# A change to a kernel

A Trainium2 kernel in raw Bass. Each change is traced through the code before it is run; then its result is given, and at the end why.

## The inputs

From the reference program:

~~~python
kernel_name = 'mk_prb_d2_jaxref_r4_83c490'
~~~

The reference program's inputs, by name, type and shape:

~~~text
L0_attn_x: float32 [32, 512, 256]
L0_attn_Wqkv: float32 [768, 256]
L0_attn_bqkv: float32 [768]
L0_attn_Wout: float32 [256, 256]
L0_attn_bout: float32 [256]
L0_ffn_weight: float32 [256, 256]
L0_ffn_aux_weight1: float32 [256, 256]
L0_ffn_aux_weight2: float32 [256, 256]
L0_ffn_bias: float32 [256]
L1_attn_W_x: float32 [256, 96]
L1_attn_W_dt: float32 [64, 256]
L1_attn_b_dt: float32 [256]
L1_attn_A_log: float32 [256, 16]
L1_attn_D: float32 [256]
L1_attn_W_out: float32 [256, 256]
L1_attn_b_out: float32 [256]
L1_ffn_enc_w: float32 [256, 512]
L1_ffn_enc_b: float32 [512]
L1_ffn_s2c_w: float32 [512, 64]
L1_ffn_s2c_b: float32 [64]
L1_ffn_r_w1: float32 [64, 64]
L1_ffn_r_b1: float32 [64]
L1_ffn_r_w2: float32 [64, 8]
L1_ffn_r_b2: float32 [8]
L1_ffn_e_w1: float32 [8, 64, 256]
L1_ffn_e_b1: float32 [8, 256]
L1_ffn_e_w2: float32 [8, 256, 64]
L1_ffn_e_b2: float32 [8, 64]
L1_ffn_c2s_w: float32 [64, 512]
L1_ffn_c2s_b: float32 [512]
L1_ffn_dec_w: float32 [512, 256]
L1_ffn_dec_b: float32 [256]
L1_ffn_ln_g: float32 [256]
L1_ffn_ln_b: float32 [256]
~~~

## The kernel

This version passes the check below. Parts that the changes do not touch are left out, as marked.

~~~python
from contextlib import ExitStack
import concourse.bass as bass
from concourse import mybir
def layered_kernel(nc, x_in, w, out):
    F32 = mybir.dt.float32
    BF16 = mybir.dt.bfloat16
    ALU = mybir.AluOpType
    ACT = mybir.ActivationFunctionType
    AX = mybir.AxisListType
    B, L, D = x_in.shape
    P = 128
    T = L // P
    KC = D // P
    H, WINDOW = 16, 64
    DH = D // H
    HH = P // DH
    G = 4
    KW = P + WINDOW
    NEG = -1e30
    N_STATES = w["L1_attn_A_log"].shape[1]
    RANK = w["L1_attn_W_dt"].shape[0]
    XD = RANK + 2 * N_STATES
    HID = w["L1_ffn_enc_w"].shape[1]
    MH = HID // P
    E, MD, EH = w["L1_ffn_e_w1"].shape
    EK = EH // P
    Q = 4
    NQ = N_STATES // Q
    LN_EPS = 1e-5
    SCAN_EPS = 1e-12
    UNITS = [(hf, a, t) for hf in range(KC) for a in range(HH // G) for t in range(T)]
    SCANS = [(c, q) for c in range(T) for q in range(NQ)]
    NU, NS = len(UNITS), len(SCANS)
    ctx = ExitStack()
    with ctx:
        def sb(name, shape, dt=F32):
            return ctx.enter_context(nc.sbuf_tensor(name, shape, dt))
        ident = sb("ident", [P, P])
        ident16 = sb("ident16", [P, P], BF16)
        ones = sb("ones", [P, P])
        ones16 = sb("ones16", [P, P], BF16)
        upto = sb("upto", [P, P])
        after = sb("after", [P, P])
# ... lines 44 to 64 left out
        decay = sb("decay", [P, N_STATES, D])
# ... lines 66 to 78 left out
        qT = sb("qT", [P, KC, L])
        kT = sb("kT", [P, KC, WINDOW + L])
        vh = sb("vh", [P, T, H, 2 * DH])
        th = sb("th", [P, T, D])
        pr = [sb(f"pr{i}", [P, G, 2 * P]) for i in range(2)]
        prT = [sb(f"prT{i}", [P, G, 2, P]) for i in range(2)]
        aT = sb("aT", [P, KC, L])
        x1 = sb("x1", [P, T, D])
        big = sb("big", [P, 8 * 1024])
        qm = big[:, :].rearrange("p (h l) -> p h l", h=HH * KC)
        tmp = [big[:, 1024 * i:1024 * (i + 1)].rearrange("p (q d) -> p q d", q=Q) for i in range(8)]
        e_t, ee_t, f_t, x_t = tmp[0:2], tmp[2:4], tmp[4:6], tmp[6:8]
        stat = sb("stat", [P, T, 6])
        mv = sb("mv", [P, T, 2])
        rstd = sb("rstd", [P, T])
# ... lines 94 to 97 left out
        bc = sb("bc", [P, T, 2 * N_STATES])
        z = sb("z", [P, T, D])
        az = sb("az", [P, T, D])
        delta, gg = az, z
        dsum = sb("dsum", [P, 2, D])
        tail = sb("tail", [P, T, D])
        fsum = sb("fsum", [P, NQ, Q * D])
        ysum = sb("ysum", [P, T, D])
# ... lines 106 to 117 left out
        ps = [ctx.enter_context(nc.psum_tensor(f"ps{i}", [P, 1024], F32)) for i in range(4)]
        s_slot = [(2, 0, 1)[u % 3] for u in range(NU)]
        W_LOADS = 76
        C_ALL = 33
        WT_ALL = 82
        PER = {}
        def sem(name, per):
            s = ctx.enter_context(nc.semaphore(name))
            PER[id(s)] = per
            return s
# ... lines 128 to 131 left out
        wt = sem("wt", 0)
        x_in_s = sem("x_loaded", 16)
        stored = sem("stored", 16)
        passed = sem("passed", 0)
# ... lines 136 to 139 left out
        xn_s = [sem(f"xnorm{i}", T) for i in range(2)]
# ... lines 141 to 149 left out
        th_s = sem("th", 1)
# ... lines 151 to 167 left out
        bc_s = sem("bc", 1)
# ... lines 169 to 175 left out
        yu = sem("yu", 1)
        tail_ps = sem("tail_ps", 1)
        tail_s = sem("tail", 1)
        et = sem("et", NS)
        ee1 = sem("e", NS)
        ee2 = sem("e_eps", NS)
        f_s = sem("f", NS * Q)
        rc_s = sem("rc", NS)
        sc_ps = sem("scan_ps", NS)
        xx = sem("xx", NS * Q)
        fs = sem("fsum", NQ * (T - 1))
        ya = sem("yadd", NS * 3)
        yT_ps = sem("yT_ps", 1)
        yT_s = sem("yT", 1)
        y1_ps = sem("y1_ps", 1)
# ... lines 191 to 215 left out
        x_v = x_in.rearrange("b (t p) d -> b p t d", p=P)
# ... lines 217 to 227 left out
        nsel = big[0:N_STATES, 20 * D:20 * D + N_STATES * P].rearrange("p (n m) -> p n m", n=N_STATES)
        br = fsum[:, :, :].rearrange("p a b -> p (a b)")[:, 0:7 * 512].rearrange("p (k c) -> p k c", k=7)
        ROWS = (0, 32, 64)
        @block.sync
        def _(sp):
            def col(v):
                return v.rearrange("(m p) -> p m", p=P)
            def row(v):
                return v.rearrange("(a n) -> a n", a=1)
            sp.wait_ge(const, 7)
            loads = [
                (wqkv_n, w["L0_attn_Wqkv"].rearrange("(m p) c -> p m c", p=P)),
# ... lines 240 to 277 left out
            with nc.allow_non_contiguous_dma("small vectors, once"):
                for dst, src in loads:
                    sp.dma_start(dst, src).then_inc(w_in, 16)
            assert len(loads) == W_LOADS
            sp.sem_inc(stored, 16)
            sp.dma_start(xb[:, :, :], x_v[0]).then_inc(x_in_s, 16)
            with sp.Fori(0, B - 1) as it:
                def n(s, k):
                    return it * PER[id(s)] + k
                nxt = x_v[bass.ds(it + 1, 1)].rearrange("o p t d -> p (o t) d")
                dst = o_v[bass.ds(it, 1)].rearrange("o p t d -> p (o t) d")
                sp.wait_ge(xn_s[0], n(xn_s[0], T))
                sp.wait_ge(xth, n(xth, 1))
                sp.dma_start(xb[:, :, :], nxt).then_inc(x_in_s, 16)
                sp.wait_ge(out_s, n(out_s, T))
                sp.dma_start(dst, ob[:, :, :]).then_inc(stored, 16)
            sp.wait_ge(out_s, B * T)
            sp.dma_start(o_v[B - 1], ob[:, :, :]).then_inc(stored, 16)
            sp.wait_ge(stored, 16 * (B + 1))
        @block.gpsimd
        def _(pool):
            def keep(t, pattern, base, mult, fill, last=const):
                pool.affine_select(out=t, in_=t, compare_op=ALU.is_ge, fill=fill, base=base,
                                   pattern=pattern, channel_multiplier=mult).then_inc(cdone, 1)
            for t in (wr1[:, :], we1[:, :, :], wc2s[:, :], br, kT[:, :, :], vh[:, :, :, :], ob[:, 0:2, :]):
                pool.memset(t, 0.0).then_inc(const, 1)
# ... lines 304 to 328 left out
            keep(mask0[:, :, :], [[0, 2], [1, KW]], -WINDOW, 0, NEG)
            pool.wait_ge(w_in, 16 * W_LOADS)
            pool.wait_ge(wt, WT_ALL)
            with pool.Fori(0, B) as it:
                def n(s, k):
                    return it * PER[id(s)] + k
                def norm(i, eps):
                    pool.wait_ge(aggr[i], n(aggr[i], T))
                    pool.tensor_tensor(rstd[:, :], mv[:, :, 1], eps[:, :], ALU.add).then_inc(var[i], 1)
                    pool.wait_ge(var[i], n(var[i], 1))
                    pool.tensor_tensor(rstd[:, :], rstd[:, :], mhalf[:, :], ALU.pow).then_inc(rstd_s[i], 1)
                norm(0, eps1)
                for hf in range(KC):
                    for a in range(HH // G):
                        pool.wait_ge(q_s, n(q_s, hf + 1))
                        pool.tensor_tensor(qm[:, hf * HH + a * G:hf * HH + (a + 1) * G, :],
                                           qT[:, hf:hf + 1, :].to_broadcast([P, G, L]),
                                           headsel[:, a * G:(a + 1) * G].unsqueeze(2).to_broadcast([P, G, L]),
                                           ALU.mult).then_inc(qm_s, 1)
                for u, (hf, a, t) in enumerate(UNITS):
                    pool.wait_ge(prc_s, n(prc_s, u + 1))
                    p = pr[u % 2][:, :, WINDOW:2 * P]
                    pool.tensor_tensor(p, p, prc[:, u % 2, :].unsqueeze(2).to_broadcast([P, G, KW]),
                                       ALU.mult).then_inc(pn, 1)
                pool.wait_ge(th_s, n(th_s, 1))
                pool.tensor_tensor(x1[:, :, :], xb[:, :, :], th[:, :, :], ALU.add).then_inc(xth, 1)
                norm(1, eps1)
                pool.wait_ge(xn_s[1], n(xn_s[1], T))
                pool.tensor_tensor(ysum[:, :, :], xn2[:, :, :], d_all[:, :].unsqueeze(1).to_broadcast([P, T, D]),
                                   ALU.mult).then_inc(yu, 1)
                pool.wait_ge(delta_s, n(delta_s, 1))
                pool.tensor_tensor(dsum[:, 1, :], delta[:, 2, :], delta[:, 3, :], ALU.add).then_inc(dsum_s, 1)
                pool.wait_ge(dsum_s, n(dsum_s, 1))
                pool.tensor_tensor(dsum[:, 0, :], delta[:, 1, :], dsum[:, 1, :], ALU.add).then_inc(dsum_s, 1)
                pool.tensor_tensor(gg[:, :, :], delta[:, :, :], xn2[:, :, :], ALU.mult).then_inc(g_s, 1)
                for v, (c, q) in enumerate(SCANS):
                    if c < T - 1:
                        pool.wait_ge(f_s, n(f_s, Q * (v + 1)))
                        f = f_t[v % 2].rearrange("p q d -> p (q d)")
                        if c == 0:
                            pool.sem_inc(passed, 1)
                            pool.tensor_copy(fsum[:, q, :], f).then_inc(fs, 1)
                        else:
                            pool.wait_ge(sc_ps, n(sc_ps, v + 1))
                            pool.tensor_tensor(fsum[:, q, :], fsum[:, q, :], f, ALU.add).then_inc(fs, 1)
                    X = x_t[v % 2]
                    pool.wait_ge(xx, n(xx, Q * (v + 1)))
                    pool.tensor_tensor(X[:, 0:2, :], X[:, 0:2, :], X[:, 2:4, :], ALU.add).then_inc(ya, 1)
                    pool.wait_ge(ya, n(ya, 3 * v + 1))
                    pool.tensor_tensor(X[:, 0, :], X[:, 0, :], X[:, 1, :], ALU.add).then_inc(ya, 1)
                    pool.wait_ge(ya, n(ya, 3 * v + 2))
                    pool.tensor_tensor(ysum[:, c, :], ysum[:, c, :], X[:, 0, :], ALU.add).then_inc(ya, 1)
                norm(2, eps4)
        @block.scalar
        def _(act):
            act.wait_ge(w_in, 16 * W_LOADS)
            act.activation(aexp, alog, ACT.Exp).then_inc(wt, 1)
            act.mul(benc[:, :], benc[:, :], 0.5).then_inc(wt, 1)
            act.mul(bc2s[:, :], bc2s[:, :], 0.5).then_inc(wt, 1)
            act.mul(bqk[:, 0, :], bqk[:, 0, :], DH ** -0.5).then_inc(wt, 1)
            act.wait_ge(wt, WT_ALL)
            with act.Fori(0, B) as it:
                def n(s, k):
                    return it * PER[id(s)] + k
                act.wait_ge(xnT_ps[0], n(xnT_ps[0], 1))
                act.activation(xnT[:, :, :].rearrange("p k l -> p (k l)"), ps[0][:, :], ACT.Copy).then_inc(xnT_s[0], 1)
                for hf in range(KC):
                    act.wait_ge(q_ps, n(q_ps, 1))
                    act.activation(qT[:, hf, :], ps[1][:, hf * L:(hf + 1) * L], ACT.Identity, bias=bqk[:, 0, hf:hf + 1],
                                   scale=DH ** -0.5).then_inc(q_s, 1)
                for hf in range(KC):
                    act.wait_ge(k_ps, n(k_ps, 1))
                    act.activation(kT[:, hf, WINDOW:WINDOW + L], ps[2][:, hf * L:(hf + 1) * L], ACT.Identity,
                                   bias=bqk[:, 1, hf:hf + 1]).then_inc(k_s, 1)
                act.wait_ge(h_ps, n(h_ps, 1))
                act.activation(th[:, :, :].rearrange("p t d -> p (t d)"), ps[1][:, :], ACT.Tanh).then_inc(th_s, 1)
                for u, (hf, a, t) in enumerate(UNITS):
                    act.wait_ge(nmax_s, n(nmax_s, u + 1))
                    if u >= 2:
                        act.wait_ge(pT_ps, n(pT_ps, u - 1))
                    for i in range(G):
                        src = ps[s_slot[u]][:, 512 * (i // 2) + KW * (i % 2):512 * (i // 2) + KW * (i % 2) + KW]
                        act.activation(pr[u % 2][:, i, WINDOW:2 * P], src, ACT.Exp, bias=nmax[:, u % 2, i:i + 1],
                                       accum_out=psm[:, u % 2, i:i + 1]).then_inc(pexp, 1)
                act.wait_ge(pv, n(pv, NU))
                act.activation(aT[:, :, :].rearrange("p k l -> p (k l)"), ps[3][:, :], ACT.Copy).then_inc(aT_s, 1)
                act.wait_ge(xnT_ps[1], n(xnT_ps[1], 1))
                act.activation(xn2T[:, :, :].rearrange("p k l -> p (k l)"), ps[0][:, :], ACT.Copy).then_inc(xnT_s[1], 1)
                act.wait_ge(xd_ps, n(xd_ps, 1))
                act.activation(xdT[:, :], ps[1][0:XD, 0:L], ACT.Copy).then_inc(xd_s, 1)
                act.wait_ge(bc_ps, n(bc_ps, 1))
                act.activation(bc[:, :, :].rearrange("p t n -> p (t n)"), ps[1][:, 0:T * 2 * N_STATES], ACT.Copy).then_inc(bc_s, 1)
                act.preload_act_table_set("natural_log_exp_and_others")
                act.wait_ge(z_s, n(z_s, 1))
                act.activation(az[:, :, :], z[:, :, :], ACT.Abs).then_inc(az_s, 1)
                act.wait_ge(az_s, n(az_s, 1))
                act.activation(az[:, :, :], az[:, :, :], ACT.Exp, scale=-1.0).then_inc(ez_s, 1)
                act.wait_ge(ez_s, n(ez_s, 1))
                act.activation(az[:, :, :], az[:, :, :], ACT.Ln, bias=1.0).then_inc(lz_s, 1)
                act.wait_ge(tail_ps, n(tail_ps, 1))
                act.wait_ge(stored, n(stored, 16))
                act.activation(tail[:, :, :].rearrange("p t d -> p (t d)"), ps[0][:, :], ACT.Copy).then_inc(tail_s, 1)
                for v in range(NS):
                    act.wait_ge(et, n(et, v + 1))
                    act.activation(e_t[v % 2], e_t[v % 2], ACT.Exp, scale=-1.0).then_inc(ee1, 1)
                    act.wait_ge(ee1, n(ee1, v + 1))
                    if v >= 2:
                        act.wait_ge(xx, n(xx, Q * (v - 1)))
                    act.activation(ee_t[v % 2], e_t[v % 2], ACT.Ln, bias=SCAN_EPS).then_inc(ee2, 1)
                    act.wait_ge(ee2, n(ee2, v + 1))
                    act.activation(ee_t[v % 2], ee_t[v % 2], ACT.Exp, scale=-1.0).then_inc(rc_s, 1)
                act.preload_act_table_set("exp_and_others")
                act.wait_ge(yT_ps, n(yT_ps, 1))
                act.activation(yT[:, :, :].rearrange("p k l -> p (k l)"), ps[0][:, :], ACT.Copy).then_inc(yT_s, 1)
                for m in range(MH):
                    act.wait_ge(enc_ps, n(enc_ps, m // 2 + 1))
                    act.activation(hidT[:, m, :], ps[1 + m // 2][:, 512 * (m % 2):512 * (m % 2) + L], ACT.Tanh,
                                   bias=benc[:, m:m + 1], scale=0.5).then_inc(ts, 1)
                act.wait_ge(cont_ps, n(cont_ps, 1))
                act.activation(contT[:, :], ps[0][:, 0:L], ACT.Identity, bias=bs2c[:, :], scale=0.5).then_inc(cont_s, 1)
                act.wait_ge(rh_ps, n(rh_ps, 1))
                act.activation(rhT[0:MD, :], ps[0][0:MD, 512:512 + L], ACT.Relu, bias=br1[:, :]).then_inc(rh_s, 1)
                act.wait_ge(route, n(route, 2))
                act.activation(rt[:, 1, :], rt[:, 0, :], ACT.Exp).then_inc(rexp, 1)
                for e in range(E):
                    act.wait_ge(e1_ps, n(e1_ps, e + 1))
                    if e >= 2:
                        act.wait_ge(e2_ps, n(e2_ps, e - 1))
                    act.activation(eh[e % 2][:, 0, :], ps[e % 2][:, 0:L], ACT.Relu, bias=be1[:, e, 0:1]).then_inc(eha, 1)
                act.wait_ge(mT_ps, n(mT_ps, 1))
                act.activation(moeT[0:MD, :], ps[0][0:MD, 0:L], ACT.Copy).then_inc(mT_s, 1)
# ... lines 460 to 466 left out
        def _(dve):
            dve.wait_ge(w_in, 16 * W_LOADS)
            dve.wait_ge(cdone, C_ALL)
            k = 4
            dve.wait_ge(wt, k)
            def prep(i, out_ap, in_ap):
                dve.wait_ge(wt_ps, i + 1)
                dve.tensor_copy(out_ap, in_ap).then_inc(wt, 1)
            prep(0, wqkvT[:, 0, :], ps[0][:, 0:768])
            prep(1, wqkvT[:, 1, :], ps[1][:, 0:768])
# ... lines 477 to 480 left out
            prep(6, aT16, ps[2][0:N_STATES, 0:D])
            for j in range(4):
                prep(7 + j, decay[:, 4 * j:4 * j + 4, :].rearrange("p n d -> p (n d)"), ps[3 if j % 2 else 0][:, :])
            dve.wait_ge(wt_ps, 12)
            dve.scalar_tensor_tensor(out=bs2c[:, :], in0=ps[1][:, 512:513], scalar=0.5, in1=bs2c[:, :],
                                     op0=ALU.mult, op1=ALU.add).then_inc(wt, 1)
            for i in range(2):
                dve.scalar_tensor_tensor(out=br[:, BDEC, i * D:(i + 1) * D], in0=br[:, BDEC, i * D:(i + 1) * D], scalar=2.0,
                                         in1=ps[1][:, 0:D], op0=ALU.mult, op1=ALU.add).then_inc(wt, 1)
            dve.tensor_tensor(br[:, BOUT1, :], br[:, BOUT1, :], ob[:, 0:2, :].rearrange("p a d -> p (a d)"),
                              ALU.add).then_inc(wt, 1)
            k = 4 + 11 + 4
            dve.wait_ge(wt, k)
            part = [qT[:, :, :].rearrange("p k l -> p (k l)")[:, 256 * i:256 * (i + 1)].bitcast(BF16) for i in range(2)]
            for kk in range(7):
                for j, r in enumerate(ROWS):
                    dve.tensor_copy(part[0], br[:, kk, :]).then_inc(wt, 1)
                    k += 1
                    dve.wait_ge(wt, k)
                    dve.tensor_copy(biasrow[r:r + 1, kk, :], part[0][r:r + 1, :]).then_inc(wt, 1)
                    dve.tensor_tensor(br[:, kk, :], br[:, kk, :], part[0], ALU.subtract).then_inc(wt, 1)
                    k += 2
                    dve.wait_ge(wt, k)
            assert k == WT_ALL, k
            with dve.Fori(0, B) as it:
                def n(s, k):
                    return it * PER[id(s)] + k
                def norm(i, src, ready, need):
                    for t in range(T):
                        dve.wait_ge(ready, need(t))
                        dve.bn_stats(stat[:, t, :], src[:, t, :]).then_inc(stats[i], 1)
                    for t in range(T):
                        dve.wait_ge(stats[i], n(stats[i], t + 1))
                        dve.sem_inc(passed, 1)
                        dve.bn_aggr(mv[:, t, :], stat[:, t, :]).then_inc(aggr[i], 1)
                norm(0, xb, x_in_s, lambda t: n(x_in_s, 16))
                dve.wait_ge(rstd_s[0], n(rstd_s[0], 1))
                for t in range(T):
                    dve.tensor_scalar(xn[:, t, :], xb[:, t, :], mv[:, t, 0:1], rstd[:, t:t + 1], ALU.subtract,
                                      ALU.mult).then_inc(xn_s[0], 1)
                dve.wait_ge(v_ps, n(v_ps, 1))
                for par in range(2):
# ... lines 523 to 525 left out
                def row_max(u):
                    dve.wait_ge(s_ps, n(s_ps, u + 1))
                    src = ps[s_slot[u]][:, :].rearrange("p (b x) -> p b x", b=2)[:, :, 0:2 * KW]
                    dve.tensor_reduce(nmax[:, u % 2, :], src.rearrange("p b (i k) -> p b i k", i=2), AX.X, ALU.max,
                                      negate=True).then_inc(nmax_s, 1)
                row_max(0)
                row_max(1)
                for u, (hf, a, t) in enumerate(UNITS):
# ... lines 534 to 539 left out
                    w0 = 1 if t == 0 else 0
                    dve.tensor_copy(prT[u % 2][:, :, w0:2, :], src[:, :, w0:2, :]).then_inc(pT_s, 1)
                    if u + 2 < NU:
                        row_max(u + 2)
                dve.wait_ge(y0_ps, n(y0_ps, 1))
                dve.wait_ge(xth, n(xth, 1))
                dve.tensor_tensor(x1[:, :, :], x1[:, :, :], ps[0][:, :].rearrange("p (t d) -> p t d", t=T),
                                  ALU.add).then_inc(x1_s, 1)
                norm(1, x1, x1_s, lambda t: n(x1_s, 1))
                dve.wait_ge(rstd_s[1], n(rstd_s[1], 1))
                for t in range(T):
                    dve.tensor_scalar(xn2[:, t, :], x1[:, t, :], mv[:, t, 0:1], rstd[:, t:t + 1], ALU.subtract,
                                      ALU.mult).then_inc(xn_s[1], 1)
                dve.wait_ge(dt_ps, n(dt_ps, 1))
                dve.tensor_copy(z[:, :, :].rearrange("p t d -> p (t d)"), ps[2][:, :]).then_inc(z_s, 1)
                dve.wait_ge(lz_s, n(lz_s, 1))
                dve.scalar_tensor_tensor(out=delta[:, :, :], in0=z[:, :, :], scalar=0.0, in1=az[:, :, :], op0=ALU.max,
                                         op1=ALU.add).then_inc(delta_s, 1)
                def exponents(v):
                    c, q = SCANS[v]
                    if v >= 2:
                        dve.wait_ge(ee2, n(ee2, v - 1))
                    dve.tensor_tensor(e_t[v % 2], tail[:, c:c + 1, :].to_broadcast([P, Q, D]),
                                      decay[:, q * Q:(q + 1) * Q, :], ALU.mult).then_inc(et, 1)
                dve.wait_ge(tail_s, n(tail_s, 1))
                dve.wait_ge(g_s, n(g_s, 1))
                dve.wait_ge(bc_s, n(bc_s, 1))
                exponents(0)
                for v, (c, q) in enumerate(SCANS):
                    if v + 1 < NS:
                        exponents(v + 1)
                    dve.wait_ge(ee1, n(ee1, v + 1))
                    if v >= 2:
                        dve.wait_ge(sc_ps, n(sc_ps, v - 1))
                        if SCANS[v - 2][0] < T - 1:
                            dve.wait_ge(fs, n(fs, v - 1))
                    for i in range(Q):
                        s = q * Q + i
                        dve.scalar_tensor_tensor(out=f_t[v % 2][:, i, :], in0=e_t[v % 2][:, i, :],
                                                 scalar=bc[:, c, s:s + 1], in1=gg[:, c, :], op0=ALU.mult,
                                                 op1=ALU.mult).then_inc(f_s, 1)
                    dve.wait_ge(rc_s, n(rc_s, v + 1))
                    dve.wait_ge(sc_ps, n(sc_ps, v + 1))
                    if v >= 2:
                        dve.wait_ge(ya, n(ya, 3 * (v - 1)))
                    for i in range(Q):
                        s = q * Q + i
                        dve.scalar_tensor_tensor(out=x_t[v % 2][:, i, :], in0=ps[1 + v % 2][:, i * D:(i + 1) * D],
                                                 scalar=bc[:, c, N_STATES + s:N_STATES + s + 1],
                                                 in1=ee_t[v % 2][:, i, :], op0=ALU.mult, op1=ALU.mult).then_inc(xx, 1)
                dve.wait_ge(y1_ps, n(y1_ps, 1))
                dve.tensor_tensor(x1[:, :, :], x1[:, :, :], ps[3][:, :].rearrange("p (t d) -> p t d", t=T),
                                  ALU.add).then_inc(x2_s, 1)
                def step(k):
                    dve.wait_ge(route, n(route, k))
                lg = ps[0][:, 0:T * E].rearrange("p (t e) -> p t e", t=T)
                r3 = [rt[:, j, :].rearrange("p (t e) -> p t e", t=T) for j in range(8)]
                pr3 = [pair[:, j, :].rearrange("p (i e) -> p i e", e=E) for j in range(2)]
                dve.wait_ge(lg_ps, n(lg_ps, 1))
                dve.tensor_reduce(rs[:, 0, :], lg, AX.X, ALU.max).then_inc(route, 1)
                step(1)
                dve.tensor_tensor(r3[0], lg, rs[:, 0, :].unsqueeze(2).to_broadcast([P, T, E]), ALU.subtract).then_inc(route, 1)
                step(2)
                lj = r3[0].unsqueeze(2).to_broadcast([P, T, E, E])
# ... lines 604 to 650 left out
        def _(pe):
# ... lines 652 to 695 left out
            mm.then_inc(wt_ps, 1)
            pe.wait_ge(wt, WT_ALL)
            def bias(out_ap, k):
                pe.matmul(out_ap, ones16[:, :], biasrow[:, k, :], start=True, stop=False)
            def tiles(slot, lhsT, rhs, k_n, k):
                for t in range(T):
                    if t % 2 == 0:
                        bias(ps[slot][:, t * D:(t + 2) * D], k)
                    for c in range(k_n):
                        mm = pe.matmul(ps[slot][:, t * D:(t + 1) * D], lhsT[:, c, t * P:(t + 1) * P], rhs[:, c, :],
                                       start=False, stop=c == k_n - 1 and t % 2 == 1)
                return mm
            with pe.Fori(0, B) as it:
                def n(s, k):
                    return it * PER[id(s)] + k
                def turned(i, src):
                    for t in range(T):
                        pe.wait_ge(xn_s[i], n(xn_s[i], t + 1))
                        for c in range(KC):
                            mm = pe.transpose(ps[0][:, c * L + t * P:c * L + (t + 1) * P], src[:, t, c * P:(c + 1) * P],
                                              ident[:, :])
                    mm.then_inc(xnT_ps[i], 1)
                    pe.wait_ge(xnT_s[i], n(xnT_s[i], 1))
# ... lines 719 to 791 left out
                        mm = pe.matmul(ps[0][:, c * D:(c + 1) * D], ones[:, :], later, start=False, stop=True)
                mm.then_inc(tail_ps, 1)
                pe.wait_ge(bc_s, n(bc_s, 1))
                for v, (c, q) in enumerate(SCANS):
                    pe.wait_ge(f_s, n(f_s, Q * (v + 1)))
                    if v >= 2:
                        pe.wait_ge(xx, n(xx, Q * (v - 1)))
                    if c:
                        pe.wait_ge(fs, n(fs, v - NQ + 1))
                    for b in range(2):
                        o = ps[1 + v % 2][:, 512 * b:512 * (b + 1)]
                        mm = pe.matmul(o, upto[:, :], f_t[v % 2].rearrange("p q d -> p (q d)")[:, 512 * b:512 * (b + 1)],
                                       start=True, stop=c == 0)
                        if c:
                            mm = pe.matmul(o, ones[:, :], fsum[:, q, 512 * b:512 * (b + 1)], start=False, stop=True)
                    mm.then_inc(sc_ps, 1)
                pe.wait_ge(ya, n(ya, 3 * NS))
                for t in range(T):
                    for c in range(KC):
                        mm = pe.transpose(ps[0][:, c * L + t * P:c * L + (t + 1) * P], ysum[:, t, c * P:(c + 1) * P],
                                          ident[:, :])
                mm.then_inc(yT_ps, 1)
                pe.wait_ge(yT_s, n(yT_s, 1))
                tiles(3, yT, wo1, KC, BOUT1).then_inc(y1_ps, 1)
                pe.wait_ge(xx, n(xx, Q * NS))
                for m in range(MH):
                    for c in range(KC):
                        mm = pe.matmul(ps[1 + m // 2][:, 512 * (m % 2):512 * (m % 2) + L], wenc[:, c, m * P:(m + 1) * P],
# ... lines 820 to 827 left out
                pe.wait_ge(cont_s, n(cont_s, 1))
                pe.matmul(ps[0][0:MD, 512:512 + L], wr1[:, :], contT[:, :], start=True, stop=True).then_inc(rh_ps, 1)
                pe.wait_ge(rh_s, n(rh_s, 1))
                for t in range(T):
                    mm = pe.matmul(ps[0][:, t * E:(t + 1) * E], rhT[:, t * P:(t + 1) * P], wr2[:, :], start=True, stop=True)
                mm.then_inc(lg_ps, 1)
                def expert_in(e):
                    if e == 0:
                        pe.wait_ge(route, n(route, 2))
                    if e >= 2:
                        pe.wait_ge(eha, n(eha, e - 1))
                        pe.wait_ge(ehv, n(ehv, e - 1))
                    for k in range(EK):
                        mm = pe.matmul(ps[e % 2][:, 512 * k:512 * k + L], we1[:, e, k * P:(k + 1) * P], contT[:, :],
                                       start=True, stop=True)
                    mm.then_inc(e1_ps, 1)
# ... lines 844 to 871 left out
def kernel(**inputs):
# ... lines 873 to 878 left out
    for name in inputs:
        a = _np.ascontiguousarray(inputs[name])
        arrays[f"in_{name}_dram"] = a
        args[name] = nc.dram_tensor(f"in_{name}_dram", a.shape, _mybir.dt.from_np(a.dtype), kind="ExternalInput").ap()
    x = args.pop("L0_attn_x")
    out = nc.dram_tensor("out_0_dram", x.shape, _mybir.dt.float32, kind="ExternalOutput").ap()
# ... lines 885 to 888 left out
~~~

## The check

Each version is built for the chip and then run in the instruction-level simulator with its race detector on. The run must end, and the outputs must be finite and agree with the reference within bounds. A version can fail by a data race, a semaphore race, a deadlock, NaN or inf, wrong values, a read of memory that it has not written, or a refusal by the build. The simulator fills memory that was never written with NaN and refuses most reads of bytes that still belong to an earlier tile.

## Change 1, to the kernel above

~~~diff
--- before.py
+++ after.py
@@ -29,8 +29,8 @@
     LN_EPS = 1e-5
     SCAN_EPS = 1e-12
     UNITS = [(hf, a, t) for hf in range(KC) for a in range(HH // G) for t in range(T)]
-    SCANS = [(c, q) for c in range(T) for q in range(NQ)]
-    NU, NS = len(UNITS), len(SCANS)
+    NU = len(UNITS)
+    ZERO_FROM = 110.0
     ctx = ExitStack()
     with ctx:
         def sb(name, shape, dt=F32):
@@ -87,7 +87,14 @@
         big = sb("big", [P, 8 * 1024])
         qm = big[:, :].rearrange("p (h l) -> p h l", h=HH * KC)
         tmp = [big[:, 1024 * i:1024 * (i + 1)].rearrange("p (q d) -> p q d", q=Q) for i in range(8)]
-        e_t, ee_t, f_t, x_t = tmp[0:2], tmp[2:4], tmp[4:6], tmp[6:8]
+        e_t, ee_t = tmp[0:NQ], tmp[NQ:2 * NQ]
+        x_t = [p[:, :, :, :].rearrange("p q w l -> p q (w l)") for p in prT]
+        f_later = th[:, :, :]
+        x_later = qT[:, :, :].rearrange("p k (a d) -> p (k a) d", d=D)
+        least_a = sb("least_a", [P, NQ])
+        least_t = sb("least_t", [P, T - 1])
+        past = sb("past", [P, NQ, T - 1])
+        first_c = sb("first_c", [P, NQ], mybir.dt.int32)
         stat = sb("stat", [P, T, 6])
         mv = sb("mv", [P, T, 2])
         rstd = sb("rstd", [P, T])
@@ -119,7 +126,7 @@
         s_slot = [(2, 0, 1)[u % 3] for u in range(NU)]
         W_LOADS = 76
         C_ALL = 33
-        WT_ALL = 82
+        WT_ALL = 83
         PER = {}
         def sem(name, per):
             s = ctx.enter_context(nc.semaphore(name))
@@ -176,15 +183,24 @@
         yu = sem("yu", 1)
         tail_ps = sem("tail_ps", 1)
         tail_s = sem("tail", 1)
-        et = sem("et", NS)
-        ee1 = sem("e", NS)
-        ee2 = sem("e_eps", NS)
-        f_s = sem("f", NS * Q)
-        rc_s = sem("rc", NS)
-        sc_ps = sem("scan_ps", NS)
-        xx = sem("xx", NS * Q)
-        fs = sem("fsum", NQ * (T - 1))
-        ya = sem("yadd", NS * 3)
+        first_s = sem("first", 6)
+        et = sem("et", NQ)
+        ee1 = sem("e", NQ)
+        ee2 = sem("e_eps", NQ)
+        f_s = sem("f", NQ)
+        rc_s = sem("rc", NQ)
+        sc_ps = sem("scan_ps", NQ)
+        xx = sem("xx", NQ)
+        ya = sem("yadd", NQ * 3)
+        et_l = sem("et_later", 0)
+        e_l = sem("e_later", 0)
+        ln_l = sem("e_eps_later", 0)
+        rc_l = sem("rc_later", 0)
+        f_l = sem("f_later", 0)
+        ps_l = sem("scan_ps_later", 0)
+        x_l = sem("xx_later", 0)
+        fs_l = sem("fsum_later", 0)
+        y_l = sem("yadd_later", 0)
         yT_ps = sem("yT_ps", 1)
         yT_s = sem("yT", 1)
         y1_ps = sem("y1_ps", 1)
@@ -228,6 +244,18 @@
         nsel = big[0:N_STATES, 20 * D:20 * D + N_STATES * P].rearrange("p (n m) -> p n m", n=N_STATES)
         br = fsum[:, :, :].rearrange("p a b -> p (a b)")[:, 0:7 * 512].rearrange("p (k c) -> p k c", k=7)
         ROWS = (0, 32, 64)
+        def first_tiles(eng, n):
+            eng.wait_ge(first_s, n(first_s, 6))
+            eng.sem_inc(passed, 1)
+            return [eng.value_load(first_c[P - 1:P, q:q + 1], min_val=0, max_val=T - 1) for q in range(NQ)]
+        def later_tiles(eng, c0, done, unit):
+            for q in range(NQ):
+                with eng.If(c0[q] < T - 1):
+                    with eng.Fori(c0[q] + 1, T) as c:
+                        unit(q, c, eng.snap(done))
+                        eng.reg_add(done, done, 1)
+            k = eng.snap(done)
+            return k
         @block.sync
         def _(sp):
             def col(v):
@@ -284,12 +312,14 @@
             with sp.Fori(0, B - 1) as it:
                 def n(s, k):
                     return it * PER[id(s)] + k
-                nxt = x_v[bass.ds(it + 1, 1)].rearrange("o p t d -> p (o t) d")
+                after_it = sp.snap(it + 1)
+                nxt = x_v[bass.ds(after_it, 1)].rearrange("o p t d -> p (o t) d")
                 dst = o_v[bass.ds(it, 1)].rearrange("o p t d -> p (o t) d")
-                sp.wait_ge(xn_s[0], n(xn_s[0], T))
                 sp.wait_ge(xth, n(xth, 1))
+                sp.sem_inc(passed, 1)
                 sp.dma_start(xb[:, :, :], nxt).then_inc(x_in_s, 16)
                 sp.wait_ge(out_s, n(out_s, T))
+                sp.sem_inc(passed, 1)
                 sp.dma_start(dst, ob[:, :, :]).then_inc(stored, 16)
             sp.wait_ge(out_s, B * T)
             sp.dma_start(o_v[B - 1], ob[:, :, :]).then_inc(stored, 16)
@@ -329,6 +359,9 @@
             keep(mask0[:, :, :], [[0, 2], [1, KW]], -WINDOW, 0, NEG)
             pool.wait_ge(w_in, 16 * W_LOADS)
             pool.wait_ge(wt, WT_ALL)
+            pool.sem_inc(y_l, 3)
+            done = pool.alloc_register("later_pool")
+            pool.reg_mov(done, 0)
             with pool.Fori(0, B) as it:
                 def n(s, k):
                     return it * PER[id(s)] + k
@@ -361,23 +394,31 @@
                 pool.wait_ge(dsum_s, n(dsum_s, 1))
                 pool.tensor_tensor(dsum[:, 0, :], delta[:, 1, :], dsum[:, 1, :], ALU.add).then_inc(dsum_s, 1)
                 pool.tensor_tensor(gg[:, :, :], delta[:, :, :], xn2[:, :, :], ALU.mult).then_inc(g_s, 1)
-                for v, (c, q) in enumerate(SCANS):
-                    if c < T - 1:
-                        pool.wait_ge(f_s, n(f_s, Q * (v + 1)))
-                        f = f_t[v % 2].rearrange("p q d -> p (q d)")
-                        if c == 0:
-                            pool.sem_inc(passed, 1)
-                            pool.tensor_copy(fsum[:, q, :], f).then_inc(fs, 1)
-                        else:
-                            pool.wait_ge(sc_ps, n(sc_ps, v + 1))
-                            pool.tensor_tensor(fsum[:, q, :], fsum[:, q, :], f, ALU.add).then_inc(fs, 1)
-                    X = x_t[v % 2]
-                    pool.wait_ge(xx, n(xx, Q * (v + 1)))
+                c0 = first_tiles(pool, n)
+                for q in range(NQ):
+                    X = x_t[q % 2]
+                    pool.wait_ge(xx, n(xx, q + 1))
                     pool.tensor_tensor(X[:, 0:2, :], X[:, 0:2, :], X[:, 2:4, :], ALU.add).then_inc(ya, 1)
-                    pool.wait_ge(ya, n(ya, 3 * v + 1))
+                    pool.wait_ge(ya, n(ya, 3 * q + 1))
                     pool.tensor_tensor(X[:, 0, :], X[:, 0, :], X[:, 1, :], ALU.add).then_inc(ya, 1)
-                    pool.wait_ge(ya, n(ya, 3 * v + 2))
-                    pool.tensor_tensor(ysum[:, c, :], ysum[:, c, :], X[:, 0, :], ALU.add).then_inc(ya, 1)
+                    pool.wait_ge(ya, n(ya, 3 * q + 2))
+                    pool.sem_inc(passed, 1)
+                    y = ysum[:, bass.ds(c0[q], 1), :]
+                    pool.tensor_tensor(y, y, X[:, 0:1, :], ALU.add).then_inc(ya, 1)
+                def later(q, c, k):
+                    X = x_later
+                    pool.wait_ge(ps_l, k + 1)
+                    pool.tensor_tensor(fsum[:, q, :].rearrange("p (a d) -> p a d", a=Q),
+                                       fsum[:, q, :].rearrange("p (a d) -> p a d", a=Q), f_later, ALU.add).then_inc(fs_l, 1)
+                    pool.wait_ge(x_l, k + 1)
+                    pool.tensor_tensor(X[:, 0:2, :], X[:, 0:2, :], X[:, 2:4, :], ALU.add).then_inc(y_l, 1)
+                    pool.wait_ge(y_l, k * 3 + 4)
+                    pool.tensor_tensor(X[:, 0, :], X[:, 0, :], X[:, 1, :], ALU.add).then_inc(y_l, 1)
+                    pool.wait_ge(y_l, k * 3 + 5)
+                    pool.sem_inc(passed, 1)
+                    y = ysum[:, bass.ds(c, 1), :]
+                    pool.tensor_tensor(y, y, X[:, 0:1, :], ALU.add).then_inc(y_l, 1)
+                later_tiles(pool, c0, done, later)
                 norm(2, eps4)
         @block.scalar
         def _(act):
@@ -387,6 +428,8 @@
             act.mul(bc2s[:, :], bc2s[:, :], 0.5).then_inc(wt, 1)
             act.mul(bqk[:, 0, :], bqk[:, 0, :], DH ** -0.5).then_inc(wt, 1)
             act.wait_ge(wt, WT_ALL)
+            done = act.alloc_register("later_act")
+            act.reg_mov(done, 0)
             with act.Fori(0, B) as it:
                 def n(s, k):
                     return it * PER[id(s)] + k
@@ -418,7 +461,6 @@
                 act.activation(xdT[:, :], ps[1][0:XD, 0:L], ACT.Copy).then_inc(xd_s, 1)
                 act.wait_ge(bc_ps, n(bc_ps, 1))
                 act.activation(bc[:, :, :].rearrange("p t n -> p (t n)"), ps[1][:, 0:T * 2 * N_STATES], ACT.Copy).then_inc(bc_s, 1)
-                act.preload_act_table_set("natural_log_exp_and_others")
                 act.wait_ge(z_s, n(z_s, 1))
                 act.activation(az[:, :, :], z[:, :, :], ACT.Abs).then_inc(az_s, 1)
                 act.wait_ge(az_s, n(az_s, 1))
@@ -428,16 +470,24 @@
                 act.wait_ge(tail_ps, n(tail_ps, 1))
                 act.wait_ge(stored, n(stored, 16))
                 act.activation(tail[:, :, :].rearrange("p t d -> p (t d)"), ps[0][:, :], ACT.Copy).then_inc(tail_s, 1)
-                for v in range(NS):
-                    act.wait_ge(et, n(et, v + 1))
-                    act.activation(e_t[v % 2], e_t[v % 2], ACT.Exp, scale=-1.0).then_inc(ee1, 1)
-                    act.wait_ge(ee1, n(ee1, v + 1))
-                    if v >= 2:
-                        act.wait_ge(xx, n(xx, Q * (v - 1)))
-                    act.activation(ee_t[v % 2], e_t[v % 2], ACT.Ln, bias=SCAN_EPS).then_inc(ee2, 1)
-                    act.wait_ge(ee2, n(ee2, v + 1))
-                    act.activation(ee_t[v % 2], ee_t[v % 2], ACT.Exp, scale=-1.0).then_inc(rc_s, 1)
-                act.preload_act_table_set("exp_and_others")
+                c0 = first_tiles(act, n)
+                for q in range(NQ):
+                    act.wait_ge(et, n(et, q + 1))
+                    act.activation(e_t[q], e_t[q], ACT.Exp, scale=-1.0).then_inc(ee1, 1)
+                for q in range(NQ):
+                    act.wait_ge(ee1, n(ee1, q + 1))
+                    act.activation(ee_t[q], e_t[q], ACT.Ln, bias=SCAN_EPS).then_inc(ee2, 1)
+                for q in range(NQ):
+                    act.wait_ge(ee2, n(ee2, q + 1))
+                    act.activation(ee_t[q], ee_t[q], ACT.Exp, scale=-1.0).then_inc(rc_s, 1)
+                def later(q, c, k):
+                    act.wait_ge(et_l, k + 1)
+                    act.activation(e_t[q], e_t[q], ACT.Exp, scale=-1.0).then_inc(e_l, 1)
+                    act.wait_ge(e_l, k + 1)
+                    act.activation(ee_t[q], e_t[q], ACT.Ln, bias=SCAN_EPS).then_inc(ln_l, 1)
+                    act.wait_ge(ln_l, k + 1)
+                    act.activation(ee_t[q], ee_t[q], ACT.Exp, scale=-1.0).then_inc(rc_l, 1)
+                later_tiles(act, c0, done, later)
                 act.wait_ge(yT_ps, n(yT_ps, 1))
                 act.activation(yT[:, :, :].rearrange("p k l -> p (k l)"), ps[0][:, :], ACT.Copy).then_inc(yT_s, 1)
                 for m in range(MH):
@@ -481,6 +531,9 @@
             prep(6, aT16, ps[2][0:N_STATES, 0:D])
             for j in range(4):
                 prep(7 + j, decay[:, 4 * j:4 * j + 4, :].rearrange("p n d -> p (n d)"), ps[3 if j % 2 else 0][:, :])
+            dve.wait_ge(wt, 4 + 11)
+            dve.tensor_reduce(least_a[:, :], decay[:, :, :].rearrange("p (q i) d -> p q (i d)", q=NQ), AX.X,
+                              ALU.min).then_inc(wt, 1)
             dve.wait_ge(wt_ps, 12)
             dve.scalar_tensor_tensor(out=bs2c[:, :], in0=ps[1][:, 512:513], scalar=0.5, in1=bs2c[:, :],
                                      op0=ALU.mult, op1=ALU.add).then_inc(wt, 1)
@@ -489,7 +542,7 @@
                                          in1=ps[1][:, 0:D], op0=ALU.mult, op1=ALU.add).then_inc(wt, 1)
             dve.tensor_tensor(br[:, BOUT1, :], br[:, BOUT1, :], ob[:, 0:2, :].rearrange("p a d -> p (a d)"),
                               ALU.add).then_inc(wt, 1)
-            k = 4 + 11 + 4
+            k = 4 + 11 + 5
             dve.wait_ge(wt, k)
             part = [qT[:, :, :].rearrange("p k l -> p (k l)")[:, 256 * i:256 * (i + 1)].bitcast(BF16) for i in range(2)]
             for kk in range(7):
@@ -502,6 +555,8 @@
                     k += 2
                     dve.wait_ge(wt, k)
             assert k == WT_ALL, k
+            done = dve.alloc_register("later_dve")
+            dve.reg_mov(done, 0)
             with dve.Fori(0, B) as it:
                 def n(s, k):
                     return it * PER[id(s)] + k
@@ -555,38 +610,65 @@
                 dve.wait_ge(lz_s, n(lz_s, 1))
                 dve.scalar_tensor_tensor(out=delta[:, :, :], in0=z[:, :, :], scalar=0.0, in1=az[:, :, :], op0=ALU.max,
                                          op1=ALU.add).then_inc(delta_s, 1)
-                def exponents(v):
-                    c, q = SCANS[v]
-                    if v >= 2:
-                        dve.wait_ge(ee2, n(ee2, v - 1))
-                    dve.tensor_tensor(e_t[v % 2], tail[:, c:c + 1, :].to_broadcast([P, Q, D]),
-                                      decay[:, q * Q:(q + 1) * Q, :], ALU.mult).then_inc(et, 1)
+                rows = slice(P - 32, P)
                 dve.wait_ge(tail_s, n(tail_s, 1))
+                dve.tensor_reduce(least_t[rows, :], tail[rows, 0:T - 1, :], AX.X, ALU.min).then_inc(first_s, 1)
+                for c in range(1, T - 1):
+                    dve.wait_ge(first_s, n(first_s, c))
+                    dve.tensor_tensor(least_t[rows, c:c + 1], least_t[rows, c:c + 1], least_t[rows, c - 1:c],
+                                      ALU.min).then_inc(first_s, 1)
+                dve.wait_ge(first_s, n(first_s, T - 1))
+                dve.tensor_tensor(past[rows, :, :], least_t[rows, :].unsqueeze(1).to_broadcast([32, NQ, T - 1]),
+                                  least_a[rows, :].unsqueeze(2).to_broadcast([32, NQ, T - 1]), ALU.mult).then_inc(first_s, 1)
+                dve.wait_ge(first_s, n(first_s, T))
+                dve.tensor_scalar(past[rows, :, :], past[rows, :, :], ZERO_FROM, None, ALU.is_gt).then_inc(first_s, 1)
+                dve.wait_ge(first_s, n(first_s, T + 1))
+                with nc.allow_low_precision("counts of at most three"):
+                    dve.tensor_reduce(first_c[rows, :], past[rows, :, :], AX.X, ALU.add).then_inc(first_s, 1)
+                c0 = first_tiles(dve, n)
+                def exponents(q, c):
+                    return dve.tensor_tensor(e_t[q], tail[:, bass.ds(c, 1), :].to_broadcast([P, Q, D]),
+                                             decay[:, q * Q:(q + 1) * Q, :], ALU.mult)
+                def inputs(q, c, dst):
+                    for i in range(Q):
+                        s = q * Q + i
+                        last = dve.scalar_tensor_tensor(out=dst[:, i, :], in0=e_t[q][:, i, :],
+                                                        scalar=bc[:, bass.ds(c, 1), s:s + 1].rearrange("p a n -> p (a n)"),
+                                                        in1=gg[:, bass.ds(c, 1), :].rearrange("p a d -> p (a d)"),
+                                                        op0=ALU.mult, op1=ALU.mult)
+                    return last
+                def outputs(q, c, slot, dst):
+                    for i in range(Q):
+                        s = N_STATES + q * Q + i
+                        last = dve.scalar_tensor_tensor(out=dst[:, i, :], in0=ps[slot][:, i * D:(i + 1) * D],
+                                                        scalar=bc[:, bass.ds(c, 1), s:s + 1].rearrange("p a n -> p (a n)"),
+                                                        in1=ee_t[q][:, i, :], op0=ALU.mult, op1=ALU.mult)
+                    return last
                 dve.wait_ge(g_s, n(g_s, 1))
                 dve.wait_ge(bc_s, n(bc_s, 1))
-                exponents(0)
-                for v, (c, q) in enumerate(SCANS):
-                    if v + 1 < NS:
-                        exponents(v + 1)
-                    dve.wait_ge(ee1, n(ee1, v + 1))
-                    if v >= 2:
-                        dve.wait_ge(sc_ps, n(sc_ps, v - 1))
-                        if SCANS[v - 2][0] < T - 1:
-                            dve.wait_ge(fs, n(fs, v - 1))
-                    for i in range(Q):
-                        s = q * Q + i
-                        dve.scalar_tensor_tensor(out=f_t[v % 2][:, i, :], in0=e_t[v % 2][:, i, :],
-                                                 scalar=bc[:, c, s:s + 1], in1=gg[:, c, :], op0=ALU.mult,
-                                                 op1=ALU.mult).then_inc(f_s, 1)
-                    dve.wait_ge(rc_s, n(rc_s, v + 1))
-                    dve.wait_ge(sc_ps, n(sc_ps, v + 1))
-                    if v >= 2:
-                        dve.wait_ge(ya, n(ya, 3 * (v - 1)))
-                    for i in range(Q):
-                        s = q * Q + i
-                        dve.scalar_tensor_tensor(out=x_t[v % 2][:, i, :], in0=ps[1 + v % 2][:, i * D:(i + 1) * D],
-                                                 scalar=bc[:, c, N_STATES + s:N_STATES + s + 1],
-                                                 in1=ee_t[v % 2][:, i, :], op0=ALU.mult, op1=ALU.mult).then_inc(xx, 1)
+                for q in range(NQ):
+                    exponents(q, c0[q]).then_inc(et, 1)
+                f_q = [fsum[:, q, :].rearrange("p (i d) -> p i d", i=Q) for q in range(NQ)]
+                def scan_out(q):
+                    dve.wait_ge(rc_s, n(rc_s, q + 1))
+                    dve.wait_ge(sc_ps, n(sc_ps, q + 1))
+                    if q >= 2:
+                        dve.wait_ge(ya, n(ya, 3 * (q - 1)))
+                    outputs(q, c0[q], 1 + q % 2, x_t[q % 2]).then_inc(xx, 1)
+                for q in range(NQ):
+                    dve.wait_ge(ee1, n(ee1, q + 1))
+                    inputs(q, c0[q], f_q[q]).then_inc(f_s, 1)
+                for q in range(NQ):
+                    scan_out(q)
+                def later(q, c, k):
+                    dve.wait_ge(y_l, k * 3 + 3)
+                    exponents(q, c).then_inc(et_l, 1)
+                    dve.wait_ge(e_l, k + 1)
+                    inputs(q, c, f_later).then_inc(f_l, 1)
+                    dve.wait_ge(rc_l, k + 1)
+                    dve.wait_ge(ps_l, k + 1)
+                    outputs(q, c, 1, x_later).then_inc(x_l, 1)
+                later_tiles(dve, c0, done, later)
                 dve.wait_ge(y1_ps, n(y1_ps, 1))
                 dve.tensor_tensor(x1[:, :, :], x1[:, :, :], ps[3][:, :].rearrange("p (t d) -> p t d", t=T),
                                   ALU.add).then_inc(x2_s, 1)
@@ -705,6 +787,8 @@
                         mm = pe.matmul(ps[slot][:, t * D:(t + 1) * D], lhsT[:, c, t * P:(t + 1) * P], rhs[:, c, :],
                                        start=False, stop=c == k_n - 1 and t % 2 == 1)
                 return mm
+            done = pe.alloc_register("later_pe")
+            pe.reg_mov(done, 0)
             with pe.Fori(0, B) as it:
                 def n(s, k):
                     return it * PER[id(s)] + k
@@ -792,20 +876,28 @@
                         mm = pe.matmul(ps[0][:, c * D:(c + 1) * D], ones[:, :], later, start=False, stop=True)
                 mm.then_inc(tail_ps, 1)
                 pe.wait_ge(bc_s, n(bc_s, 1))
-                for v, (c, q) in enumerate(SCANS):
-                    pe.wait_ge(f_s, n(f_s, Q * (v + 1)))
-                    if v >= 2:
-                        pe.wait_ge(xx, n(xx, Q * (v - 1)))
-                    if c:
-                        pe.wait_ge(fs, n(fs, v - NQ + 1))
+                c0 = first_tiles(pe, n)
+                for q in range(NQ):
+                    pe.wait_ge(f_s, n(f_s, q + 1))
+                    if q >= 2:
+                        pe.wait_ge(xx, n(xx, q - 1))
                     for b in range(2):
-                        o = ps[1 + v % 2][:, 512 * b:512 * (b + 1)]
-                        mm = pe.matmul(o, upto[:, :], f_t[v % 2].rearrange("p q d -> p (q d)")[:, 512 * b:512 * (b + 1)],
-                                       start=True, stop=c == 0)
-                        if c:
-                            mm = pe.matmul(o, ones[:, :], fsum[:, q, 512 * b:512 * (b + 1)], start=False, stop=True)
+                        mm = pe.matmul(ps[1 + q % 2][:, 512 * b:512 * (b + 1)], upto[:, :],
+                                       fsum[:, q, 512 * b:512 * (b + 1)], start=True, stop=True)
                     mm.then_inc(sc_ps, 1)
-                pe.wait_ge(ya, n(ya, 3 * NS))
+                pe.wait_ge(xx, n(xx, NQ))
+                pe.sem_inc(passed, 1)
+                def later(q, c, k):
+                    pe.wait_ge(f_l, k + 1)
+                    for b in range(2):
+                        pe.matmul(ps[1][:, 512 * b:512 * (b + 1)], ones[:, :], fsum[:, q, 512 * b:512 * (b + 1)],
+                                  start=True, stop=False)
+                        mm = pe.matmul(ps[1][:, 512 * b:512 * (b + 1)], upto[:, :],
+                                       f_later.rearrange("p q d -> p (q d)")[:, 512 * b:512 * (b + 1)], start=False, stop=True)
+                    mm.then_inc(ps_l, 1)
+                k = later_tiles(pe, c0, done, later)
+                pe.wait_ge(ya, n(ya, 3 * NQ))
+                pe.wait_ge(y_l, k * 3 + 3)
                 for t in range(T):
                     for c in range(KC):
                         mm = pe.transpose(ps[0][:, c * L + t * P:c * L + (t + 1) * P], ysum[:, t, c * P:(c + 1) * P],
@@ -813,7 +905,6 @@
                 mm.then_inc(yT_ps, 1)
                 pe.wait_ge(yT_s, n(yT_s, 1))
                 tiles(3, yT, wo1, KC, BOUT1).then_inc(y1_ps, 1)
-                pe.wait_ge(xx, n(xx, Q * NS))
                 for m in range(MH):
                     for c in range(KC):
                         mm = pe.matmul(ps[1 + m // 2][:, 512 * (m % 2):512 * (m % 2) + L], wenc[:, c, m * P:(m + 1) * P],
~~~

### Trace

1. The diff in order.
- `SCANS`/`NS` go. `ZERO_FROM` arrives.
- `e_t`, `ee_t` take all eight slices of `big`. `x_t` aliases `prT`, `f_later` aliases `th`, `x_later` aliases `qT`. `least_a`, `least_t`, `past`, `first_c` are new.
- `WT_ALL` 82 to 83. Scan semaphores count per `q`; nine "later" ones and `first_s` are added.
- `first_tiles` and `later_tiles` add `value_load`, `If`, `Fori`.
- SP drops its `xn_s[0]` wait.
- Pool, ACT, DVE and PE scans are split into a first tile plus runtime later tiles. ACT preloads go. DVE reduces `decay` in setup.
- PE loses `wait_ge(xx, Q * NS)`.

2. Shapes. `decay` is filled by four preps of 1024 columns, so N_STATES=16, D=256, Q=4, NQ=4. `ps[0]` holds KC*L=1024, so L=512, T=4, KC=2. `prT` [P,4,2,128] becomes [P,4,256]; `th` is [P,4,256]; `qT` [P,2,512] splits to [P,4,256]. All match `[:, i, :]` for i in 0..3. New SBUF is 16+12+48+16 bytes per partition, against nothing removed; small.

3. Does the `wt` count close? ACT gives 4, preps 11, making 15. The new reduce waits for 15 and makes 16; four more make 20, equal to `4 + 11 + 5`. Then 7*3*3=63 gives 83. Some PE setup waits on `wt` are left out; PE's matmul for `wt_ps` 12 follows at most the preps, and the new increment comes after 15 and before the DVE's wait for 12, needing nothing from PE. The read of `decay` has its producers waited for.

4. `first_s`. Reduce makes 1; c=1 waits 1, makes 2; c=2 waits 2, makes 3; the product waits 3, makes 4; `is_gt` waits 4, makes 5; the add waits 5, makes 6. PER is 6. Each same-engine read after write has a wait, which the Trainium skill's VectorE page demands. Rows 96..127 are written and only row 127 is loaded. The int32 count sits under `allow_low_precision`.

5. Is skipping tiles exact? `past[c]` is true when the running minimum of `tail` times the group's least `decay` exceeds 110. exp(-110) is about 1.7e-48, below the smallest fp32 subnormal. The lowest tail of a tile should stand on row 127, since `tail` sums later steps of positive `delta`. So `e`=0, `f`=0, the prefix is 0 and the output is 0/1e-12=0. `least_t` is monotone by the running min, so the count is a prefix length, 0..3. Skipped tiles keep only the D term from `yu`. The exact tail matmuls are partly left out.

6. Base loop, q=0,1,2,3. DVE writes `e_t[q]`, `et` 1..4. ACT does all Exp, then Ln into `ee_t[q]`, then Exp, each behind its own count. DVE `inputs` waits `ee1` q+1 and writes `fsum[:, q]`, last of four increments `f_s`. The skill states VectorE's queue is strict FIFO, so the last of four covers the others. PE q=2 waits `xx` 1, freeing `ps[1]`; q=3 waits 2, freeing `ps[2]`. DVE q=2 waits `ya` 3, q=3 waits 6, freeing `x_t`. DVE finishes all inputs before `scan_out(0)`, and PE q=0 needs only `f_s` 1: no cycle.

7. `x_t` over `prT`: could PE still read attention weights? DVE passed `y0_ps` before norm 1, and that follows the attention products through `aT_s`. Next iteration's `prT` copy comes after PE's `ya` and `y_l` waits. No gap there.

8. Later unit, k=0. `y_l` starts at 3 by Pool's `sem_inc`. DVE waits 3, writes `e_t[q]`; ACT waits `et_l` 1, goes through `e_l`, `ln_l`, `rc_l`; DVE writes `f_later`, `f_l` 1; PE adds ones@`fsum` and upto@`f_later` into both banks of `ps[1]`, `ps_l` 1. Pool then adds `f_later` into `fsum` and folds `x_later`: `y_l` 4, 5, 6, waiting 4 and 5. Unit k=1 waits 6. A middle unit k=5 waits 18, and the previous unit ended at 3*4+6=18. After the last, PE waits 3k+3. Register `done` advances equally on four engines, because all load the same `first_c`.

9. `fs_l` is never waited on: can PE read `fsum` before Pool's add? The add precedes the three `y_l` instructions on Pool, which itself waits on `y_l`; DVE waits the full count before `f_l`, and PE waits `f_l`. Each core owns its partitions and the queue is FIFO. The same count releases `f_later` and `x_later`.

10. `c0[q]`=3: `If` false, no units; `c0`=0: c=1,2,3. `bass.ds(c, 1)` stays within T. Different q on one `ysum` tile: Pool's next write follows waits on later Pool increments, so the earlier write has finished.

11. PSUM. First later matmul in `ps[1]`: PE waits `xx` NQ. Consecutive units: the previous `outputs` precedes `f_l` on DVE. The encoder writes `ps[1]`, `ps[2]` after `xx` 4 and `y_l` 3k+3, which follows `x_l`. The removed wait is therefore covered.

12. Wraparound. ACT rewrites `th` and `qT`, and Pool rewrites `qm` in `big`, only after PE products of the next iteration, which follow `y_l`, hence all readers. `first_c` is rewritten after every engine has contributed later work. Hidden uses of these buffers in the feed-forward part cannot be seen.

13. SP: `xb` is overwritten after `xth` alone. Pool reached `xth` through `th_s`, ACT through `h_ps`, PE after waiting `xn_s[0]` T in `turned`. DVE's `xb` reads are thus ordered by a chain.

14. The removed preloads: the skill says the back end puts a table load before every activation that needs one, so Ln and Exp stay correct. Dynamic pointer scalars and `in1` on DVE keep partition dim 0; registers only move the offset. The skill does not say how many registers a builder allows; each engine holds about four `c0`, `done` and loop counters.

15. Forecast: no fault was met. The riskiest new access is PE's read of `fsum` after Pool's dynamic add, closed by `dve.wait_ge(y_l, k * 3 + 3)`. What remains is the builder's treatment of nested runtime loops and left-out buffer uses. A pass is expected.

Verdict before the run: it passes the check (chance of passing: 77 in 100).

### Result

The version passed the check.

## Why change 1 passed

A near version failed with a data race:

~~~text
RaceCondition: Single-core race (core 0)
READ(ysum) without proper synchronization with prior op WRITE(ysum) which is Pool instruction #91, but this READ is only synchronized with Pool instructions through #90.
Prior Instruction I-483 :  PL TensorTensor out=[dt.float32@ysum_set:R[Pool_tmp_488][[1024, 128], [1, 256]]] in=[dt.float32@ysum_set:R[Pool_tmp_488][[1024, 128], [1, 256]], dt.float32@qT_set:[[1024, 128], [1, 256]]] op=AluOpType.add  update:S[yadd_later]++1
[cut]
~~~

From that version to this one:

~~~diff
--- before.py
+++ after.py
@@ -202,5 +202,4 @@
         fs_l = sem("fsum_later", 0)
         y_l = sem("yadd_later", 0)
-        y_all = sem("y_all", 1)
         yT_ps = sem("yT_ps", 1)
         yT_s = sem("yT", 1)
@@ -248,13 +247,14 @@
         def first_tiles(eng, n):
             eng.wait_ge(first_s, n(first_s, 6))
+            eng.sem_inc(passed, 1)
             return [eng.value_load(first_c[P - 1:P, q:q + 1], min_val=0, max_val=T - 1) for q in range(NQ)]
         def later_tiles(eng, c0, done, unit):
-            k = eng.snap(done)
             for q in range(NQ):
                 with eng.If(c0[q] < T - 1):
                     with eng.Fori(c0[q] + 1, T) as c:
-                        unit(q, c, k + (c - c0[q] - 1))
-                k = eng.snap(k + (T - 1) - c0[q])
-            eng.reg_mov(done, k)
+                        unit(q, c, eng.snap(done))
+                        eng.reg_add(done, done, 1)
+            k = eng.snap(done)
+            return k
         @block.sync
         def _(sp):
@@ -316,5 +316,4 @@
                 nxt = x_v[bass.ds(after_it, 1)].rearrange("o p t d -> p (o t) d")
                 dst = o_v[bass.ds(it, 1)].rearrange("o p t d -> p (o t) d")
-                sp.wait_ge(xn_s[0], n(xn_s[0], T))
                 sp.wait_ge(xth, n(xth, 1))
                 sp.sem_inc(passed, 1)
@@ -421,5 +420,4 @@
                     pool.tensor_tensor(y, y, X[:, 0:1, :], ALU.add).then_inc(y_l, 1)
                 later_tiles(pool, c0, done, later)
-                pool.sem_inc(y_all, 1)
                 norm(2, eps4)
         @block.scalar
@@ -889,4 +887,5 @@
                     mm.then_inc(sc_ps, 1)
                 pe.wait_ge(xx, n(xx, NQ))
+                pe.sem_inc(passed, 1)
                 def later(q, c, k):
                     pe.wait_ge(f_l, k + 1)
@@ -897,6 +896,7 @@
                                        f_later.rearrange("p q d -> p (q d)")[:, 512 * b:512 * (b + 1)], start=False, stop=True)
                     mm.then_inc(ps_l, 1)
-                later_tiles(pe, c0, done, later)
-                pe.wait_ge(y_all, n(y_all, 1))
+                k = later_tiles(pe, c0, done, later)
+                pe.wait_ge(ya, n(ya, 3 * NQ))
+                pe.wait_ge(y_l, k * 3 + 3)
                 for t in range(T):
                     for c in range(KC):
~~~

The place most easily broken is PE's transpose of `ysum` after the scan. Pool's last write there is the add with `.then_inc(ya, 1)` or, when later tiles run, the one with `.then_inc(y_l, 1)`. PE now waits on both counts: `pe.wait_ge(ya, n(ya, 3 * NQ))`, 12 per image, and `pe.wait_ge(y_l, k * 3 + 3)`. `y_l` starts at 3 and gains 3 per unit, so k finished units give exactly 3k+3. The k that `later_tiles` returns is the running count `done`.

The near version had PE wait on `y_all`, raised by a bare `pool.sem_inc(y_all, 1)` after the adds. The message names Pool #91, the `ysum` add that updates `yadd_later`, and says the read is ordered only through #90. That fits: before #91 Pool waits `pool.wait_ge(y_l, k * 3 + 5)`, which proves the fold before it, and nothing proves #91 itself.

The deciding rule is in the Trainium skill's PSUM page: a sequencer instruction's increment waits only for earlier instructions to be dispatched, while an increment attached to the engine instruction fires on completion. The message agrees.

The trace in hindsight. Step 8 decided the case: it recounts `y_l` as 4, 5, 6 for k=0 and 18 before k=5, and ends with PE waiting 3k+3. Step 15 ranks the `fsum` read as riskiest, closed by `dve.wait_ge(y_l, k * 3 + 3)`; the near version broke instead at the `ysum` read, which the trace never sets beside Pool's last add. Step 7 names both PE waits, but for another buffer. Steps 5, 12 and 13 lean partly on left-out lines (the tail matmuls, feed-forward uses, `h_ps`), and step 14's register budget is a guess. The pass settles that the builder accepts the nested runtime loops and registers, and that the checker finds no race in the hidden uses; it does not settle the chip.

To carry over. When a consumer's wait is rebuilt around runtime loops, check that the semaphore it names is incremented by the last writing engine instruction itself, by a later engine instruction of that engine, by a drain of that engine, or by an instruction issued behind a wait on that write or behind such a drain (as DVE's `f_l` is behind its wait on `y_l`), and not by a separate `sem_inc` with no wait on that write and no drain before it, then recount the total, including the case of zero trips.
